# Rebalancing of DMA queues, PE and Vector work in the final combine, and the timing of the opening loads, in the GAT + MoE kernel

A Trainium2 kernel in raw Bass, reviewed for correctness before it was run.

## The reference

~~~python
import numpy as np
import jax
import jax.numpy as jnp
def _softmax(x, axis=-1):
    return jax.nn.softmax(x, axis=axis)
def _gelu(x):
    return jax.nn.gelu(x, approximate=True)
def _silu(x):
    return jax.nn.silu(x)
def _sigmoid(x):
    return jax.nn.sigmoid(x)
def _layernorm(x, axis=-1, eps=1e-05):
    m = jnp.mean(x, axis=axis, keepdims=True)
    v = jnp.var(x, axis=axis, keepdims=True)
    return (x - m) / jnp.sqrt(v + eps)
def _scatter_add(tgt, idx, src, axis=0):
    return tgt.at[idx].add(src)
def _segment_sum(src, seg, n):
    return jax.ops.segment_sum(src, seg, n)
kernel_name = 'mk_gnn_ffn_d1_gnn_r8_256db6'
def setup_inputs(seed: int=0):
    np.random.seed(seed)
    _w = jnp.asarray
    def _rec_inputs():
        import jax
        import jax.numpy as jnp
        _gk = jax.random.key(seed)
        x = -8.776e-05 + 1 * jax.random.normal(jax.random.fold_in(_gk, 1), (2500, 256), jnp.float32)
        src = jax.random.randint(jax.random.fold_in(_gk, 2), (80000,), 0, 2500, jnp.int32)
        dst = jax.random.randint(jax.random.fold_in(_gk, 3), (80000,), 0, 2500, jnp.int32)
        _o = jnp.argsort(dst, stable=True)
        src = src[_o]
        dst = dst[_o]
        return (x, src, dst)
    x, src, dst = _rec_inputs()
    def _L0_gnn_setup():
        import jax, jax.numpy as jnp
        import numpy as np
        N = 2500
        E = 80000
        F_IN = 256
        H = 4
        F_OUT = 64
        NEG_SLOPE = 0.2
        key = jax.random.key(seed)
        k = jax.random.split(key, 6)
        x = jax.random.normal(k[0], (N, F_IN), jnp.float32)
        edge_src = jax.random.randint(k[1], (E,), 0, N, jnp.int32)
        edge_dst = jax.random.randint(k[2], (E,), 0, N, jnp.int32)
        W = jax.random.normal(k[3], (H, F_IN, F_OUT), jnp.float32) * (1.0 / np.sqrt(F_IN))
        a_src = jax.random.normal(k[4], (H, F_OUT), jnp.float32) * 0.1
        a_dst = jax.random.normal(k[5], (H, F_OUT), jnp.float32) * 0.1
        return {'x': x, 'edge_src': edge_src, 'edge_dst': edge_dst, 'W': W, 'a_src': a_src, 'a_dst': a_dst}
    _L0_gnn_all = _L0_gnn_setup()
    _L0_gnn_in = {k: v for k, v in _L0_gnn_all.items() if k in ('W', 'a_src', 'a_dst')}
    del _L0_gnn_all
    def _L0_ffn_setup():
        import jax, jax.numpy as jnp
        import numpy as np
        E = 8
        K = 2
        D = 256
        H = 512
        DOUT = 256
        EPS = 1e-05
        key = jax.random.key(seed)
        ks = jax.random.split(key, 9)
        s = 0.02
        return {'x': jax.random.normal(ks[0], (4, 1024, D), jnp.float32), 'gamma': 1.0 + 0.05 * jax.random.normal(ks[1], (D,), jnp.float32), 'beta': 0.05 * jax.random.normal(ks[2], (D,), jnp.float32), 'Wr': 0.01 * jax.random.normal(ks[3], (D, E), jnp.float32), 'br': jnp.zeros((E,), jnp.float32), 'W1': s * jax.random.normal(ks[4], (E, D, H), jnp.float32), 'b1': s * jax.random.normal(ks[5], (E, H), jnp.float32), 'W2': s * jax.random.normal(ks[6], (E, H, DOUT), jnp.float32), 'b2': s * jax.random.normal(ks[7], (E, DOUT), jnp.float32)}
    _L0_ffn_all = _L0_ffn_setup()
    _L0_ffn_in = {k: v for k, v in _L0_ffn_all.items() if k in ('gamma', 'beta', 'Wr', 'br', 'W1', 'b1', 'W2', 'b2')}
    del _L0_ffn_all
    return {'x': x, 'src': src, 'dst': dst, 'L0_gnn_W': _L0_gnn_in['W'], 'L0_gnn_a_src': _L0_gnn_in['a_src'], 'L0_gnn_a_dst': _L0_gnn_in['a_dst'], 'L0_ffn_gamma': _L0_ffn_in['gamma'], 'L0_ffn_beta': _L0_ffn_in['beta'], 'L0_ffn_Wr': _L0_ffn_in['Wr'], 'L0_ffn_br': _L0_ffn_in['br'], 'L0_ffn_W1': _L0_ffn_in['W1'], 'L0_ffn_b1': _L0_ffn_in['b1'], 'L0_ffn_W2': _L0_ffn_in['W2'], 'L0_ffn_b2': _L0_ffn_in['b2']}
def reference(x, src, dst, L0_gnn_W, L0_gnn_a_src, L0_gnn_a_dst, L0_ffn_gamma, L0_ffn_beta, L0_ffn_Wr, L0_ffn_br, L0_ffn_W1, L0_ffn_b1, L0_ffn_W2, L0_ffn_b2):
    import jax
    import jax.numpy as jnp
    def _L0_gnn_ref(x, edge_src, edge_dst, W, a_src, a_dst):
        import jax, jax.numpy as jnp
        import numpy as np
        N = 2500
        E = 80000
        F_IN = 256
        H = 4
        F_OUT = 64
        NEG_SLOPE = 0.2
        h = jnp.einsum('nf,hfo->nho', x, W)
        e_s = jnp.einsum('nho,ho->nh', h, a_src)
        e_d = jnp.einsum('nho,ho->nh', h, a_dst)
        scores = jax.nn.leaky_relu(e_s[edge_src] + e_d[edge_dst], NEG_SLOPE)
        m = jax.ops.segment_max(scores, edge_dst, num_segments=N)
        m = jnp.where(jnp.isfinite(m), m, 0.0)
        ex = jnp.exp(scores - m[edge_dst])
        denom = jax.ops.segment_sum(ex, edge_dst, num_segments=N)
        alpha = ex / jnp.maximum(denom[edge_dst], 1e-09)
        msg = alpha[:, :, None] * h[edge_src]
        agg = jax.ops.segment_sum(msg, edge_dst, num_segments=N)
        return jax.nn.relu(agg).reshape(N, H * F_OUT)
    def _L0_ffn_ref(x, gamma, beta, Wr, br, W1, b1, W2, b2):
        import jax, jax.numpy as jnp
        import numpy as np
        E = 8
        K = 2
        D = 256
        H = 512
        DOUT = 256
        EPS = 1e-05
        mu = jnp.mean(x, axis=-1, keepdims=True)
        var = jnp.mean(jnp.square(x - mu), axis=-1, keepdims=True)
        xn = (x - mu) * jax.lax.rsqrt(var + EPS) * gamma + beta
        logits = jnp.einsum('bsd,de->bse', xn, Wr) + br
        top_vals, top_idx = jax.lax.top_k(logits, K)
        w = jax.nn.softmax(top_vals, axis=-1)
        w_full = jnp.einsum('bsk,bske->bse', w, jax.nn.one_hot(top_idx, E, dtype=w.dtype))
        y = jnp.zeros(x.shape[:-1] + (DOUT,), x.dtype)
        for e in range(E):
            h = jax.nn.gelu(jnp.einsum('bsd,dh->bsh', xn, W1[e]) + b1[e], approximate=False)
            y_e = jnp.einsum('bsh,hd->bsd', h, W2[e]) + b2[e]
            y = y + y_e * w_full[..., e, None]
        return y
    x = x + _L0_gnn_ref(_layernorm(x, axis=-1), src, dst, L0_gnn_W, L0_gnn_a_src, L0_gnn_a_dst)
    x = x + _L0_ffn_ref(_layernorm(x, axis=-1)[None], L0_ffn_gamma, L0_ffn_beta, L0_ffn_Wr, L0_ffn_br, L0_ffn_W1, L0_ffn_b1, L0_ffn_W2, L0_ffn_b2)[0]
    return x
_drawn_inputs = setup_inputs
def setup_inputs(seed=0):
    import zlib
    import numpy as np
    out = dict(_drawn_inputs(seed))
    spreads = {'L0_ffn_br': (0.0, 0.1)}
    factors = {'L0_ffn_gamma': 5.929, 'L0_ffn_beta': 4.756, 'L0_ffn_b1': 8.0, 'L0_ffn_b2': 4.279}
    for name, (base, spread) in spreads.items():
        noise = np.random.default_rng([zlib.crc32(name.encode()), seed]).standard_normal(out[name].shape)
        drawn = base * np.exp(spread * noise) if base else spread * noise
        out[name] = jnp.asarray(drawn.astype(out[name].dtype))
    for name, factor in factors.items():
        out[name] = (out[name] * factor).astype(out[name].dtype)
    return out
~~~

## The kernel before

This version passed the check below.

Parts that the change does not touch are left out, as marked.

~~~python
import concourse.bass as bass
from concourse import mybir
from contextlib import ExitStack
class Chain:
    def __init__(self, eng, sem):
        self.eng, self.sem, self.done, self.trip, self.per_trip, self.base = eng, sem, 0, 0, 0, 0
    def link(self, ins):
        self.done += 1
        ins.then_inc(self.sem, 1)
        self.eng.wait_ge(self.sem, self.done + self.trip * self.per_trip)
    def enter(self, trip, per_trip):
        self.trip, self.per_trip, self.base = trip, per_trip, self.done
    def leave(self, trips):
        assert self.done - self.base == self.per_trip, (self.done - self.base, self.per_trip)
        self.done = self.base + trips * self.per_trip
        self.trip, self.per_trip = 0, 0
def gat_moe_kernel(nc, x, src, dst, gnn_w, a_src, a_dst, gamma, beta, wr, br, w1, b1, w2, b2, out):
    fp32, bf16, i32 = mybir.dt.float32, mybir.dt.bfloat16, mybir.dt.int32
    ALU = mybir.AluOpType
    ACT = mybir.ActivationFunctionType
    AX = mybir.AxisListType
    P = 128
    N, F = x.shape
    H, _, FO = gnn_w.shape
    HF = H * FO
    KF = F // P
    E = src.shape[0]
    TPR = 5
    RL = TPR * P
    Q = E // RL
    assert Q * RL == E and Q <= P
    NB = (N + P - 1) // P
    LASTB = N - (NB - 1) * P
    CHUNKS = E // P
    G = (CHUNKS + 2 * NB - 1) // 2
    NT = 2 * G
    PH = 32
    NPH = (NT + PH - 1) // PH
    TG = (NPH * PH + P - 1) // P
    TABT = TG * P
    RING = 128
    AHEAD = 80
    SUB = P // PH
    KINDS = 3
    BT = 8
    GB = BT // 2
    NBAT = NT // BT
    PB = PH // BT
    assert NT % BT == 0 and CHUNKS * P == E and RING % PH == 0 and H * PH == P
    MW = HF + H
    NE, _, HID = w1.shape
    FC = HID // P
    BS = P
    TOP = 2
    NBLK = (TOP * N + NE * (BS - 1)) // BS
    EG = (N + BS - 1) // BS
    BIG = 1e38
    EPS = 1e-5
    h_tab = nc.dram_tensor("h_tab", (NB * P, MW), fp32).ap()
    ed_tab = nc.dram_tensor("ed_tab", (TABT * P + NB * P, H), fp32).ap()
    ed_parts = ed_tab[0:TABT * P, :].rearrange("(t i r) h -> i t (r h)", i=SUB, r=PH)
    ds_tab = nc.dram_tensor("ds_tab", (CHUNKS, 2 * P), i32).ap()
    rs_tab = nc.dram_tensor("rs_tab", (TABT, P), fp32).ap()
    chain_tab = nc.dram_tensor("chain_tab", (2, 1 + TABT * SUB), fp32).ap()
    z_tab = nc.dram_tensor("z_tab", (NB * P, F), fp32).ap()
    ys_tab = nc.dram_tensor("ys_tab", (TOP * NB * P + NBLK * BS, F), fp32).ap()
    NH = NBLK
    dst_rows = dst.rearrange("(q j) -> q j", q=Q)
    dst_chunks = dst.rearrange("(c p) -> c p", p=P)
    src_chunks = src.rearrange("(c p) -> c p", p=P)
    ctx = ExitStack()
    with ctx:
        def sb(name, shape, dt=fp32):
            return ctx.enter_context(nc.sbuf_tensor(name, shape, dt))
        def sem(name):
            return ctx.enter_context(nc.semaphore(name))
        psum = ctx.enter_context(nc.psum_tensor("psum", [P, 8, 512], fp32))
# ... lines 78 to 95 left out
        ends_f = early(1)
        row_here, row_next = early(RL, i32), early(RL, i32)
        row_step = early(RL + 1)
        inner = row_step[:, RL:RL + 1]
# ... lines 100 to 122 left out
        S_i, lo_i, hi_i, nt_i = (early(NB + 1, i32) for _ in range(4))
        d_off, full = early(NB), early(NB)
        tile_id, blk_of, chunk, pad, d_sub, key = (early(TG) for _ in range(6))
        chunk_i = early(TG, i32)
# ... lines 127 to 135 left out
        TB = sb("TB", [P, 2, P])
# ... lines 137 to 139 left out
        OHB = 4
        shared = sb("shared", [P, OHB * BT * P])
        dst_oh = shared[:, 0:OHB * BT * P].rearrange("p (u t d) -> p u t d", u=OHB, t=BT)
        rows = shared[0:1, 0:2 * TABT].rearrange("p (n t) -> p n t", n=2)
        acc = sb("acc", [P, NB, MW])
        acc_flat = acc[:, :, :].rearrange("p b w -> p (b w)")
        ident = sb("ident", [P, P])
        ones = sb("ones", [P, P])
# ... lines 148 to 151 left out
        KH = KINDS * H
# ... lines 153 to 172 left out
        NCOL = NE * FC + 2 * KF
# ... lines 174 to 205 left out
        FREED = (RING - PH) * MW
# ... lines 207 to 211 left out
        n_cmp = late(NE * EG).rearrange("p (e g) -> p e g", e=NE)
        blk_cmp = late(NBLK * (NE - 1)).rearrange("p (j e) -> p j e", j=NBLK)
        blk_f = late(NBLK)
        blk_e = late(NBLK, i32)[0:1, :]
        PAIRS = TOP * NB
        pos_i, lane_i, col_i = (late(PAIRS, i32) for _ in range(3))
        lane_f = late(PAIRS // 2, bf16)
        col_f, lane32 = late(PAIRS), late(PAIRS)
        pair_f = late(PAIRS)
        iota_b = late(P // 2, bf16)
        CH = 10
        assert PAIRS % CH == 0
        col_eq = late(2 * CH * NH // 2, bf16).rearrange("p (u i c) -> p u i c", u=2, i=CH)
        who_b, who_t, node_f, spare = late(NH), late(NH), late(NH), late(NH)
        node_ix, dest_ix = late(NH, i32), late(NH, i32)
        parts = [0]
        def over_x(width):
            a = x_again_flat[:, parts[0]:parts[0] + width]
            parts[0] += width
            assert parts[0] <= NB * F
            return a
        XB = 8
        YB = 4
        xs_in = over_x(XB * F).rearrange("p (u f) -> p u f", u=XB)
        xsT = over_x(2 * KF * BS).rearrange("p (u k n) -> p u k n", u=2, k=KF)
        h_rows = over_x(2 * HID).rearrange("p (u h) -> p u h", u=2)
        hT = exA_flat[:, 0:2 * FC * BS]\
            .rearrange("p (u c n) -> p u c n", u=2, c=FC)
        y_out = shared[:, 0:YB * F].rearrange("p (u f) -> p u f", u=YB)
        OUT_PARTS = ((0, 4), (4, 8), (8, 12), (12, 16), (16, 18), (18, NB))
        ON_PE = (3, 7, 11, 14, 15, 17)
        y_two = ring_flat[:, y_at:y_at + TOP * NB * F].rearrange("p (b k f) -> p b k f", b=NB, k=TOP)
        assert TOP * NB <= 2 * NE * KF * FC // 2 and y_at + TOP * NB * F <= RING * MW
        w_diag = shared[:, YB * F:YB * F + 2 * len(ON_PE) * P].rearrange("p (n k m) -> p n k m", k=TOP, m=P)
        lane_oh = shared[:, 0:PAIRS * P // 2].bitcast(bf16).rearrange("p (i n) -> p i n", i=PAIRS)
        col_oh = exA_flat[:, 0:PAIRS * NH].bitcast(bf16).rearrange("p (i s c) -> p i s c", i=PAIRS, s=2)
        assert used[0] <= RING * MW, used
        s_const, s_pool, s_dve = sem("s_const"), sem("s_pool"), sem("s_dve")
        x_in, w_in, a_in, ends_in = (sem(n) for n in ("x_in", "w_in", "a_in", "ends_in"))
        pads_set, bigs_set, ed_filled = sem("pads_set"), sem("bigs_set"), sem("ed_filled")
        row_diag, row_ends = sem("row_diag"), sem("row_ends")
        here_in, next_in = sem("here_in"), sem("next_in")
        step_made, passed_made, selected = sem("step_made"), sem("passed_made"), sem("selected")
        qb_ready, half_ready, counted, ds_put = (sem(n) for n in ("qb_ready", "half_ready", "counted", "ds_put"))
        q_copied = sem("q_copied")
        brow_in, S_diag, S_done = sem("brow_in"), sem("S_diag"), sem("S_done")
        chunks_ready, lay_in = sem("chunks_ready"), sem("lay_in")
        lay_ready, lay_T, lay_copied = sem("lay_ready"), sem("lay_T"), sem("lay_copied")
        cols_T, row_made, rows_in = sem("cols_T"), sem("row_made"), sem("rows_in")
        rs_stored, rs_in = sem("rs_stored"), sem("rs_in")
        var_ready, std_ready = sem("var_ready"), sem("std_ready")
        X_SETS = ((0, NB),)
        wext_ready = sem("wext_ready")
        xn_ready, xT_done, xT_copied, h_done, h_copied = (
            sem(n) for n in ("xn_ready", "xT_done", "xT_copied", "h_done", "h_copied"))
        h_stored = [sem(f"h_stored{u}") for u in range(2)]
        e_copied = sem("e_copied")
        start_ready, next_done, spos_ready = sem("start_ready"), sem("next_done"), sem("spos_ready")
        ed_put = sem("ed_put")
# ... lines 271 to 285 left out
        NSUM = len(sums)
# ... lines 287 to 289 left out
        SETS = ((0, 4), (4, 12), (12, NB))
        X1_SETS = ((0, 2), (2, 6), (6, 12), (12, NB))
        assert NB % 2 == 0 and SETS[-1][0] < NB - 1
        x_again_in = [sem(f"x_again_in{n}") for n in range(len(SETS))]
        lanes_known, lane_squared, lanes_made = (sem(n) for n in ("lanes_known", "lane_squared", "lanes_made"))
        z_stored, table_in, table_done, where_ready = (
            sem(n) for n in ("z_stored", "table_in", "table_done", "where_ready"))
        xT1_done, xT1_copied, logits_done = (
            sem(n) for n in ("xT1_done", "xT1_copied", "logits_done"))
        gap_ready, gap_exp, mask_ready, ranks_done, pos_ready = (
            sem(n) for n in ("gap_ready", "gap_exp", "mask_ready", "ranks_done", "pos_ready"))
        x1_made, w1_in, w2_in = (sem(n) for n in ("x1_made", "w1_in", "w2_in"))
        xs_got = [sem(f"xs_got{u}") for u in range(XB)]
        xsT_done, xsT_copied, l1_done, gelu_done, l2_done, y_ready = (
            sem(n) for n in ("xsT_done", "xsT_copied", "l1_done", "gelu_done", "l2_done", "y_ready"))
        rows_copied, hT_done = sem("rows_copied"), sem("hT_done")
        y_put = [sem(f"y_put{u}") for u in range(YB)]
        y_in = [sem(f"y_in{n}") for n in range(len(OUT_PARTS))]
        weights_ready, diag_made, summed, summed_copied = (
            sem(n) for n in ("weights_ready", "diag_made", "summed", "summed_copied"))
        combined = sem("combined")
        s_out = sem("s_out")
        block = ctx.enter_context(nc.Block())
        def numbers(engine, table, first, count, lo, hi):
            return nc.values_load_multi_w_load_instructions(
                table[0:1, first:first + count], engines=[engine], min_val=lo, max_val=hi,
                skip_runtime_bounds_check_because="counts of a path that is bounded by its construction")[1]
        NCONST = 9
        FEW = 4
        SUMS_AT = 3
        ROOT_AT = 16
        BR = 32
        assert NB + 1 <= BR
        SPREAD = Q // 16 * 16
        LAST16 = LASTB // 16 * 16
        CHUNKS16 = CHUNKS // 16 * 16
        assert 0 < LAST16 < LASTB and 0 < CHUNKS16 < CHUNKS
        LAYOUT_AT = (6, 7, 8)
        def load_results(queue, n):
            lo, hi = OUT_PARTS[n]
            whole, last = min(hi, NB - 1), (NB - 1) * P
            queue.dma_start(y_two[:, lo:whole, :, :].rearrange("p b k f -> p b (k f)"),
                            ys_tab[TOP * lo * P:TOP * whole * P, :].rearrange("(b p k) f -> p b (k f)", p=P, k=TOP))\
                 .then_inc(y_in[n], 16)
            if hi == NB:
                for a, b in ((0, LAST16), (LAST16, LASTB)):
                    queue.dma_start(y_two[a:b, NB - 1, :, :].rearrange("p k f -> p (k f)"),
                                    ys_tab[TOP * (last + a):TOP * (last + b), :].rearrange("(p k) f -> p (k f)", k=TOP))\
                         .then_inc(y_in[n], 16)
        @block.sync
        def _(sp):
            with nc.allow_non_contiguous_dma(reason="one element a row"):
                sp.dma_start(ends_i[0:Q, :], dst_rows[:, RL - 1:RL]).then_inc(ends_in, 16)
            for lo, hi in ((0, SPREAD), (SPREAD, Q)):
                sp.dma_start(row_here[lo:hi, :], dst_rows[lo:hi, :]).then_inc(here_in, 16)
            sp.wait_ge(pads_set, 1)
            full = (NB - 1) * P
            sp.dma_start(xs0[:, 0:NB - 1, :], x[0:full, :].rearrange("(b p) f -> p b f", p=P))\
              .then_inc(x_in, 16)
            for lo, hi in ((0, LAST16), (LAST16, LASTB)):
                sp.dma_start(xs0[lo:hi, NB - 1, :], x[full + lo:full + hi, :]).then_inc(x_in, 16)
            ds_rows = ds_tab.rearrange("c (n p) -> c n p", n=2)
            for n, chunks in enumerate((dst_chunks, src_chunks)):
                for lo, hi in ((0, CHUNKS16), (CHUNKS16, CHUNKS)):
                    sp.dma_start(ds_rows[lo:hi, n, :], chunks[lo:hi, :]).then_inc(ds_put, 16)
            for k in range(KF):
                sp.dma_start(w_ext[:, k, 0:HF].rearrange("p (h o) -> p h o", h=H),
                             gnn_w[:, k * P:(k + 1) * P, :].rearrange("h f o -> f h o"))\
                  .then_inc(w_in, 16)
            for s, a in enumerate((a_src, a_dst)):
                sp.dma_start(a_bc[:, s, :], a.rearrange("h o -> (h o)").partition_broadcast(P))\
                  .then_inc(a_in, 16)
            sp.wait_ge(bigs_set, 1)
            fill = ed_tab[0:NPH * PH * P, :].rearrange("(p a) h -> p (a h)", p=P)
            for n in range(H):
                sp.dma_start(fill[:, n * NPH * PH:(n + 1) * NPH * PH], bigs).then_inc(ed_filled, 16)
            for i in range(NB // 2):
                sp.wait_ge(h_copied, i + 1)
                sp.dma_start(h_tab[2 * i * P:(2 * i + 2) * P, :].rearrange("(b p) f -> p b f", p=P),
                             h_stage[:, i % 2, :, :]).then_inc(h_stored[i % 2], 16)
                if i == LAYOUT_AT[0] + 1:
                    sp.wait_ge(lay_ready, 1)
                    sp.dma_start(rs_tab.rearrange("(g p) e -> p g e", p=P), RS_rows).then_inc(rs_stored, 16)
                    sp.wait_ge(row_made, 1)
                    sp.dma_start(rows.rearrange("a n t -> a (n t)"), row_src[0:2 * TG, :]).then_inc(rows_in, 16)
# ... lines 375 to 412 left out
                load_X(f)
            def rows_of(table, first, lo, hi):
                return table[first + lo * P:first + hi * P, :].rearrange("(b p) f -> p b f", p=P)
            def load_w2(e):
                sp.dma_start(w2_all[:, e, :, :], w2[e, :, :].rearrange("(c p) f -> p c f", p=P))\
                  .then_inc(w2_in, 16)
            sp.wait_ge(batch_done, (NPH - 2) * PB)
            for n, (lo, hi) in enumerate(SETS):
                sp.dma_start(x_again[:, lo:min(hi, NB - 1), :], rows_of(x, 0, lo, min(hi, NB - 1)))\
                  .then_inc(x_again_in[n], 16)
            sp.dma_start(x_again[0:LASTB, NB - 1, :], x[full:N, :]).then_inc(x_again_in[-1], 16)
            sp.dma_start(x_again[LASTB:P, NB - 1, :], x[0:P - LASTB, :]).then_inc(x_again_in[-1], 16)
            for e in range(NE):
                sp.dma_start(w1_all[:, e, :].rearrange("p (k h) -> p k h", k=KF),
                             w1[e, :, :].rearrange("(k p) h -> p k h", p=P)).then_inc(w1_in, 16)
            for e in range(W2_FIRST):
                load_w2(e)
            sp.wait_ge(batch_done, (NPH - 1) * PB)
            for e in range(W2_FIRST, NE):
                load_w2(e)
            sp.wait_ge(turned_w, NPH)
            sp.dma_start(b2_bc.rearrange("p e f -> p (e f)"), b2.rearrange("e f -> (e f)").partition_broadcast(P))\
              .then_inc(b2_in, 16)
            for lo, hi in SETS:
                sp.wait_ge(normed, hi)
                sp.dma_start(rows_of(z_tab, 0, lo, hi), xn1[:, lo:hi, :]).then_inc(z_stored, 16)
            for u in range(YB):
                sp.wait_ge(y_put[u], 16 * ((NBLK - u + YB - 1) // YB))
            for n in range(0, len(OUT_PARTS), 2):
                load_results(sp, n)
            for lo, hi in OUT_PARTS:
                whole = min(hi, NB - 1)
                on_pe = sum(b < hi for b in ON_PE)
                sp.wait_ge(combined, hi - on_pe)
                sp.wait_ge(summed_copied, on_pe)
                sp.dma_start(rows_of(out, 0, lo, whole), acc[:, lo:whole, 0:F]).then_inc(s_out, 16)
            for lo, hi in ((0, LAST16), (LAST16, LASTB)):
                sp.dma_start(out[full + lo:full + hi, :], acc[lo:hi, NB - 1, 0:F]).then_inc(s_out, 16)
            sp.wait_ge(s_out, 16 * (len(OUT_PARTS) + 2))
        @block.gpsimd
        def _(pool):
            for m in (ident, shift, corner):
                pool.memset(m[:, :], 0.0).then_inc(s_pool, 1)
            pool.memset(ones[:, :], 1.0).then_inc(s_const, 1)
            pool.wait_ge(s_pool, 3)
            for m, base, mult, width in ((ident, 0, 1, P), (shift, -1, 1, P), (corner, P - 1, P, P)):
                pool.affine_select(out=m[:, :], in_=m[:, :], compare_op=ALU.not_equal, fill=1.0,
                                   base=base, pattern=[[-1, width]], channel_multiplier=mult)\
                    .then_inc(s_const, 1)
            for t, pattern, mult in ((iota_f, [[1, P]], 0), (pcol, [[1, 1]], 1), (p128, [[1, 1]], P),
                                     (node_id, [[P, NB]], 1), (tile_id, [[P, TG]], 1)):
                pool.iota(t[:, :], pattern=pattern, base=0, channel_multiplier=mult,
                          allow_small_or_imprecise_dtypes=True).then_inc(s_const, 1)
            pool.wait_ge(qb_ready, 1)
            pool.indirect_dma_start(
                out=brow[0:BR, :], out_offset=None, in_=dst_rows,
                in_offset=bass.IndirectOffsetOnAxis(ap=qbi[0:BR, 0:1], axis=0)).then_inc(brow_in, 16)
            pool.wait_ge(chunks_ready, 1)
            pool.wait_ge(ds_put, 64)
            for g in range(TG):
                pool.indirect_dma_start(
                    out=lay[:, g, :], out_offset=None, in_=ds_tab,
                    in_offset=bass.IndirectOffsetOnAxis(ap=chunk_i[:, g:g + 1], axis=0)).then_inc(lay_in, 16)
            pool.wait_ge(spos_ready, 1)
            pool.wait_ge(ed_filled, 16 * H)
            for b in range(NB):
# ... lines 479 to 490 left out
            for t in range(NT):
                if t % BT == 0 and t >= AHEAD:
                    pool.wait_ge(batch_done, (t - AHEAD) // BT + 1)
                pool.indirect_dma_start(
                    out=ring[:, t % RING, :], out_offset=None, in_=h_tab,
                    in_offset=bass.IndirectOffsetOnAxis(ap=srcP[:, t:t + 1], axis=0))\
                    .then_inc(gathered[t // PH % len(gathered)], 16)
            def fetch_slots(j):
                u = j % XB
# ... lines 500 to 504 left out
            def put_slots(j):
                pool.wait_ge(y_ready, j + 1)
                pool.indirect_dma_start(
                    out=ys_tab, out_offset=bass.IndirectOffsetOnAxis(ap=dest_ix[:, j:j + 1], axis=0),
                    in_=y_out[:, j % YB, :], in_offset=None).then_inc(y_put[j % YB], 16)
            pool.wait_ge(where_ready, 1)
            pool.wait_ge(z_stored, 16 * len(SETS))
            for j in range(XB):
                fetch_slots(j)
            pool.wait_ge(where_ready, 2)
            for j in range(NBLK):
                if j and j + XB - 1 < NBLK:
                    fetch_slots(j + XB - 1)
                put_slots(j)
        @block.tensor
        def _(pe):
# ... lines 521 to 535 left out
            for b in range(NB):
                select(b)
                if b == SUMS_AT:
                    pe.wait_ge(S_diag, 1)
                    pe.matmul(bank[7][:, Q:Q + NB + 1], ones[0:NB + 1, :], diagS[0:NB + 1, :],
# ... lines 541 to 628 left out
            def nodes_T(i):
# ... lines 630 to 632 left out
                for b in range(2):
                    for k in range(KF):
                        last = pe.transpose(bank[i % 2][:, (k * 2 + b) * P:(k * 2 + b + 1) * P],
                                            acc[:, 2 * i + b, k * P:(k + 1) * P], ident[:, :])
                last.then_inc(xT1_done, 1)
            def router(i):
# ... lines 639 to 715 left out
            hidden_T(0)
            for j in range(NBLK):
                if j + 2 < NBLK:
                    layer_1(j + 2)
                if j + 3 < NBLK:
                    slots_T(j + 3)
                if j + 1 < NBLK:
                    hidden_T(j + 1)
                layer_2(j)
            for _ in range(8):
                pe.matmul(bank[2], ones[:, :], xn1.rearrange("p b f -> p (b f)")[:, 0:512], start=True, stop=True)
            pe.wait_ge(diag_made, TOP * len(ON_PE))
            for n, b in enumerate(ON_PE):
                pe.wait_ge(y_in[[lo <= b < hi for lo, hi in OUT_PARTS].index(True)], 16)
                if n >= 2:
                    pe.wait_ge(summed_copied, n - 1)
                pe.matmul(bank[n % 2][:, 0:F], ident[:, :], acc[:, b, 0:HF], start=True, stop=False)
                pe.matmul(bank[n % 2][:, 0:F], w_diag[:, n, 0, :], y_two[:, b, 0, :], start=False, stop=False)
                pe.matmul(bank[n % 2][:, 0:F], w_diag[:, n, 1, :], y_two[:, b, 1, :], start=False, stop=True)\
                  .then_inc(summed, 1)
        @block.scalar
        def _(act):
            def count(b):
                act.wait_ge(selected, b + 1)
                u = 2 * (b % 3)
                act.activation(signs[:, b, :, :], psum[:, u:u + 2, 0:RL // 2], ACT.Sign,
                               bias=node_half[:, b:b + 1], accum_out=start[:, b:b + 1]).then_inc(counted, 1)
                act.activation(qn[:, b:b + 1], bank[u + 1][:, RL // 2:RL // 2 + 1], ACT.Copy).then_inc(q_copied, 1)
            def x_root(n):
                lo, hi = X_SETS[n]
                act.wait_ge(var_ready, n + 1)
                act.activation(rstd[:, lo:hi], sm1[:, lo:hi], ACT.Sqrt).then_inc(std_ready, 1)
            def turned(i):
                act.wait_ge(xT_done, i + 1)
                if i >= 2:
                    act.wait_ge(h_done, i - 1)
                act.activation(xT0[:, i % 2, :, :, :].rearrange("p b k n -> p (b k n)"), bank[i % 2],
                               ACT.Copy).then_inc(xT_copied, 1)
            for lo, hi in ((0, SPREAD), (SPREAD, Q - 1)):
                act.dma_start(row_next[lo:hi, :], dst_rows[lo + 1:hi + 1, :]).then_inc(next_in, 16)
            act.dma_start(row_next[Q - 1:Q, :], dst_rows[0:1, :]).then_inc(next_in, 16)
            act.wait_ge(s_const, NCONST)
            act.activation(first_root, ones[:, 0:1], ACT.Sqrt)
            act.wait_ge(half_ready, 1)
            for b in range(NB):
                count(b)
                if b == ROOT_AT:
                    x_root(0)
            turned(0)
            turned(1)
            def layout_copies(n):
                act.wait_ge(lay_T, n + 1)
                width = NPH * PH
                if n == 0:
                    act.activation(Dcol[:, 0:4 * P], soft, ACT.Copy).then_inc(lay_copied, 1)
                elif n == 1:
                    act.activation(Dcol[:, 4 * P:width], soft[:, 0:width - 4 * P], ACT.Copy)\
                       .then_inc(lay_copied, 1)
                    act.activation(srcP[:, 0:2 * P], soft[:, 2 * P:4 * P], ACT.Copy).then_inc(lay_copied, 1)
                else:
                    act.activation(srcP[:, 2 * P:width], soft[:, 0:width - 2 * P], ACT.Copy)\
                       .then_inc(lay_copied, 1)
            for i in range(NB // 2):
                if 1 < i + 1 < NB // 2:
                    turned(i + 1)
                act.wait_ge(h_done, i + 1)
                two = psum[:, 2 + 2 * (i % 2):4 + 2 * (i % 2), :]
                act.activation(e_node[:, 2 * i:2 * i + 2, :], two[:, :, HF:wide], ACT.Copy)\
                   .then_inc(e_copied, 1)
# ... lines 785 to 842 left out
            def root(n):
                lo, hi = SETS[n]
                act.wait_ge(var_ready, n + 1 + len(X_SETS))
                act.activation(rstd1[:, lo:hi], tmp1[:, lo:hi], ACT.Sqrt).then_inc(std_ready, 1)
            def normalise(n):
                act.wait_ge(norm_ready, n + 1)
                for b in range(*SETS[n]):
                    act.activation(xn1[:, b, :], acc[:, b, 0:HF], ACT.Identity, scale=rstd1[:, b:b + 1],
                                   bias=shift1[:, b:b + 1]).then_inc(normed, 1)
            def nodes_T(lo, hi):
# ... lines 853 to 870 left out
            act.activation(w_b, tmp1, ACT.Exp).then_inc(gap_exp, 1)
            act.wait_ge(lanes_known, 1)
            for n in range(1, PAIRS // CH, 2):
                for i in range(n * CH, (n + 1) * CH):
                    last = act.activation(lane_oh[:, i, :], iota_f[:, :], ACT.Square, scale=-1.0,
                                          bias=lane32[:, i:i + 1])
                last.then_inc(lane_squared, 1)
                act.wait_ge(lane_squared, n // 2 + 1)
                of = lane_oh[:, n * CH:(n + 1) * CH, :].rearrange("p i n -> p (i n)")
                act.activation(of, of, ACT.Relu, scale=-1.0, bias=ones[:, 0:1]).then_inc(lanes_made, 1)
            act.activation(fm[:, :], fm[:, :], ACT.Gelu)
            act.wait_ge(weights_ready, 1)
            for n, b in enumerate(ON_PE):
                for k, w in enumerate((w_a, w_b)):
                    act.activation(w_diag[:, n, k, :], ident[:, :], ACT.Copy, scale=w[:, b:b + 1]).then_inc(diag_made, 1)
            def hidden(j):
                u = j % 2
                e = act.value_load(blk_e[0:1, j:j + 1], min_val=0, max_val=NE - 1)
                if j >= 2:
                    act.wait_ge(l2_done, j - 1)
                act.wait_ge(hT_done, j + 1)
                for c in range(FC):
                    act.activation(hT[:, u, c, :], bank[4 + u][:, c * P:(c + 1) * P], ACT.Gelu,
                                   bias=b1_T[:, bass.ds(e * FC + c, 1)]).then_inc(gelu_done, 1)
            act.wait_ge(pos_ready, 1)
            act.wait_ge(b1_T_ready, 1)
            for j in range(NBLK):
                hidden(j)
            for u in range(YB):
                act.wait_ge(y_put[u], 16 * ((NBLK - u + YB - 1) // YB))
            for n in range(1, len(OUT_PARTS), 2):
                load_results(act, n)
            for n, b in enumerate(ON_PE):
                act.wait_ge(summed, n + 1)
                act.activation(acc[:, b, 0:HF], bank[n % 2][:, 0:F], ACT.Copy).then_inc(summed_copied, 1)
        @block.vector
        def _(v):
            c = Chain(v, s_dve)
            v.memset(xs0[:, NB - 1, :], 0.0).then_inc(pads_set, 1)
            v.memset(bigs, -BIG).then_inc(bigs_set, 1)
            for t in (part_ends, C):
                v.memset(t[:, :], 0.0)
            v.memset(A_row[:, 0:1], -BIG)
            v.memset(D_row[:, P:P + 1], -BIG)
            v.memset(RS_all[:, :, P:P + 1], -BIG)
            v.wait_ge(ends_in, 16)
            c.link(v.tensor_copy(ends_f[0:Q, :], ends_i[0:Q, :]))
            v.wait_ge(s_const, NCONST)
            v.tensor_scalar(diag[0:Q, :], ident[0:Q, 0:Q], ends_f[0:Q, 0:1], None, ALU.mult)\
             .then_inc(row_diag, 1)
            c.link(v.tensor_scalar(inner[0:Q, :], pcol[0:Q, :], Q - 1.5, None, ALU.is_lt))
            c.link(v.scalar_tensor_tensor(end_1[0:Q, :], ends_f[0:Q, :], 1.0, inner[0:Q, :], ALU.add, ALU.mult))
            c.link(v.tensor_scalar(end_of[0:Q, :], iota_f[0:Q, 0:NB], -float(P), end_1[0:Q, 0:1], ALU.mult, ALU.add))
            def node_passes(lo, hi):
                v.tensor_tensor(passed[0:Q, lo:hi, :], iota_f[0:Q, :].unsqueeze(1).broadcast_to([Q, hi - lo, P]),
                                end_of[0:Q, lo:hi].unsqueeze(2).broadcast_to([Q, hi - lo, P]), ALU.is_ge)\
                 .then_inc(passed_made, 1)
            node_passes(0, FEW)
            v.wait_ge(row_ends, 1)
            c.link(v.tensor_scalar(q_tmp, bank[7][:, 0:Q], p128[:, 0:1], None,
                                   ALU.is_lt, ALU.add, accum_out=qb[:, 0:1]))
            c.link(v.tensor_scalar(qbm[:, :], qb[:, :], float(Q - 1), None, ALU.min))
            v.tensor_copy(qbi[:, :], qbm[:, :]).then_inc(qb_ready, 1)
            v.wait_ge(here_in, 32)
            v.wait_ge(next_in, 48)
            v.scalar_tensor_tensor(row_step[0:Q, 0:RL], row_here[0:Q, :], inner[0:Q, 0:1], row_next[0:Q, :],
                                   ALU.mult, ALU.subtract).then_inc(step_made, 1)
            v.tensor_scalar(node_half, node_id, -0.5, None, ALU.add).then_inc(half_ready, 1)
            node_passes(FEW, NB)
            v.wait_ge(brow_in, 16)
            c.link(v.tensor_scalar(brow[0:BR, :], brow[0:BR, :], p128[0:BR, 0:1], None, ALU.is_lt, ALU.add,
                                   accum_out=cnt[0:BR, 0:1]))
# ... lines 943 to 952 left out
            c.link(v.tensor_copy(hi_c, hi_i))
            c.link(v.tensor_tensor(full, S_r[:, 1:NB + 1], S_r[:, 0:NB], ALU.is_gt))
            c.link(v.tensor_tensor(nt[:, 0:NB], hi_c[:, 1:NB + 1], lo_c[:, 0:NB], ALU.subtract))
            c.link(v.scalar_tensor_tensor(nt[:, 0:NB], nt[:, 0:NB], 1.0, full, ALU.add, ALU.mult))
            c.link(v.tensor_scalar(nt_i[:, 0:NB], nt[:, 0:NB], 1.0, None, ALU.add))
            c.link(v.tensor_scalar(hi_i[:, 0:NB], nt_i[:, 0:NB], 1, None, ALU.arith_shift_right))
# ... lines 959 to 1057 left out
            def flush(n):
                blks = numbers(mybir.EngineType.DVE, blk_i, n * GB, GB, 0, NB - 1)
                v.wait_ge(batch_done, n + 1)
                for g in range(GB):
                    a = acc[:, bass.ds(blks[g], 1), :].rearrange("p b w -> p (b w)")
                    v.tensor_tensor(a, a, sums[(n * GB + g) % NSUM][:, 0:MW], ALU.add).then_inc(flushed, 1)
                    v.wait_ge(flushed, n * GB + g + 1)
# ... lines 1065 to 1075 left out
            def weights(f):
                rs, rs_back, at = RS_all[:, f, 0:P], RS_all[:, f, 1:P + 1][:, ::-1], f * PH % RING
                tiles = min(PH, NT - f * PH)
                v.wait_ge(gathered[f % len(gathered)], 16 * (PH * (f // len(gathered)) + tiles))
                es, top = TB[:, 0, :], TB[:, 1, :]
                c.link(v.transpose(es.rearrange("p (h t) -> p h t", h=H),
# ... lines 1082 to 1123 left out
            def rescale(f):
                blk = numbers(mybir.EngineType.DVE, blk_i, f * PH // 2, 1, 0, NB - 1)[0]
                v.tensor_scalar(fac[:, :], soft[:, 0:H], 1.0, None, ALU.add).then_inc(fac_used, 1)
                v.wait_ge(fac_used, f)
                num = acc[:, bass.ds(blk, 1), 0:HF].rearrange("p b (h o) -> p (b h) o", h=H)
                den = acc[:, bass.ds(blk, 1), HF:MW].rearrange("p b h -> p (b h)")
                v.tensor_tensor(num, num, fac[:, :].unsqueeze(2).broadcast_to([P, H, FO]), ALU.mult)
                c.link(v.tensor_tensor(den, den, fac[:, :], ALU.mult))
# ... lines 1132 to 1190 left out
            v.wait_ge(batch_done, NBAT)
            c.link(v.tensor_scalar(rden, acc[:, :, HF:MW], 1e-9, None, ALU.max))
            c.link(v.reciprocal(rden, rden))
            x1_h = acc[:, :, 0:HF].rearrange("p b (h o) -> p b h o", h=H)
            x1 = acc[:, :, 0:HF]
            def sum_x(n):
                lo, hi = X1_SETS[n]
# ... lines 1198 to 1205 left out
            def stats(n):
                lo, hi = SETS[n]
                of = slice(lo, hi)
                v.wait_ge(x1_made, len(X1_SETS))
                for b in range(lo, hi):
                    last = v.bn_stats(st1[:, b, :], x1[:, b, :])
# ... lines 1212 to 1221 left out
            def scales(n):
                of = slice(*SETS[n])
                v.wait_ge(std_ready, n + 1 + len(X_SETS))
                c.link(v.reciprocal(rstd1[:, of], rstd1[:, of]))
                v.scalar_tensor_tensor(shift1[:, of], mean1[:, of], -1.0, rstd1[:, of],
                                       ALU.mult, ALU.mult).then_inc(norm_ready, 1)
            for n in range(len(X1_SETS)):
                sum_x(n)
            stats(0)
# ... lines 1231 to 1248 left out
            def each_e(t):
                return t.unsqueeze(2).broadcast_to([P, NB, NE])
            v.wait_ge(norm_ready, len(SETS))
            c.link(v.tensor_tensor(raw_off, each_e(shift1), each_b(wr_sum), ALU.mult))
            c.link(v.tensor_tensor(raw_off, raw_off, each_b(wr_off), ALU.add))
# ... lines 1254 to 1296 left out
            for n in range(PAIRS // CH):
# ... lines 1298 to 1308 left out
                v.wait_ge(table_in, n + 1)
            c.link(v.tensor_tensor(blk_cmp, n_excl[:, 1:NE].unsqueeze(1).broadcast_to([P, NBLK, NE - 1]),
                                   iota_f[:, 0:NBLK].unsqueeze(2).broadcast_to([P, NBLK, NE - 1]),
                                   ALU.is_le))
            c.link(v.tensor_reduce(blk_f, blk_cmp, AX.X, ALU.add))
# ... lines 1314 to 1339 left out
            def add_b2(j):
                e = v.value_load(blk_e[0:1, j:j + 1], min_val=0, max_val=NE - 1)
                v.wait_ge(l2_done, j + 1)
                if j >= YB:
                    v.wait_ge(y_put[j % YB], 16 * (j // YB))
                v.tensor_tensor(y_out[:, j % YB, :], bank[6 + j % 2][:, 0:F],
                                b2_bc[:, bass.ds(e, 1), :].rearrange("p e f -> p (e f)"), ALU.add)\
                 .then_inc(y_ready, 1)
# ... lines 1348 to 1357 left out
            rows_copy(1)
            for j in range(NBLK):
                if j + 2 < NBLK:
                    rows_copy(j + 2)
                if j + 3 < NBLK:
                    turned_copy(j + 3)
                add_b2(j)
            for n, (lo, hi) in enumerate(OUT_PARTS):
                v.wait_ge(y_in[n], 48 if hi == NB else 16)
                for b in range(lo, hi):
                    if b in ON_PE:
                        continue
                    row = x1[:, b, :]
                    c.link(v.scalar_tensor_tensor(row, y_two[:, b, 0, :], w_a[:, b:b + 1], row, ALU.mult, ALU.add))
                    v.scalar_tensor_tensor(row, y_two[:, b, 1, :], w_b[:, b:b + 1], row, ALU.mult, ALU.add)\
                     .then_inc(combined, 1)
_INS = ["x", "src", "dst", "L0_gnn_W", "L0_gnn_a_src", "L0_gnn_a_dst", "L0_ffn_gamma", "L0_ffn_beta",
        "L0_ffn_Wr", "L0_ffn_br", "L0_ffn_W1", "L0_ffn_b1", "L0_ffn_W2", "L0_ffn_b2"]
def kernel(**inputs):
# ... lines 1377 to 1382 left out
    for name in _INS:
        a = _np.ascontiguousarray(inputs[name])
        arrays[f"in_{name}"] = a
        args.append(nc.dram_tensor(f"in_{name}", a.shape, _mybir.dt.from_np(a.dtype), kind="ExternalInput").ap())
    x = inputs["x"]
    args.append(nc.dram_tensor("out", x.shape, _mybir.dt.from_np(_np.dtype("float32")), kind="ExternalOutput").ap())
# ... lines 1389 to 1392 left out
~~~

## The change

The change shortens both ends of the kernel. At the start, the `row_next` loads move from the ACT queue to SP, and the large `x` and table loads are held back until the small `brow` gather has landed; the segment sums and the square root are also taken earlier in the counting loop. At the end, SP loads all the expert results in new parts whose first part is small, and a seventh node block is combined on TensorE instead of VectorE. ACT stores the last partial block while SP stores the rest.

~~~diff
--- before.py
+++ after.py
@@ -237,10 +237,10 @@
         h_rows = over_x(2 * HID).rearrange("p (u h) -> p u h", u=2)
         hT = exA_flat[:, 0:2 * FC * BS]\
             .rearrange("p (u c n) -> p u c n", u=2, c=FC)
         y_out = shared[:, 0:YB * F].rearrange("p (u f) -> p u f", u=YB)
-        OUT_PARTS = ((0, 4), (4, 8), (8, 12), (12, 16), (16, 18), (18, NB))
-        ON_PE = (3, 7, 11, 14, 15, 17)
+        OUT_PARTS = ((0, 2), (2, 6), (6, 10), (10, 14), (14, 17), (17, NB))
+        ON_PE = (1, 5, 9, 12, 13, 16, 17)
         y_two = ring_flat[:, y_at:y_at + TOP * NB * F].rearrange("p (b k f) -> p b k f", b=NB, k=TOP)
         assert TOP * NB <= 2 * NE * KF * FC // 2 and y_at + TOP * NB * F <= RING * MW
         w_diag = shared[:, YB * F:YB * F + 2 * len(ON_PE) * P].rearrange("p (n k m) -> p n k m", k=TOP, m=P)
         lane_oh = shared[:, 0:PAIRS * P // 2].bitcast(bf16).rearrange("p (i n) -> p i n", i=PAIRS)
@@ -315,10 +315,10 @@
                 table[0:1, first:first + count], engines=[engine], min_val=lo, max_val=hi,
                 skip_runtime_bounds_check_because="counts of a path that is bounded by its construction")[1]
         NCONST = 9
         FEW = 4
-        SUMS_AT = 3
-        ROOT_AT = 16
+        SUMS_AT = 1
+        ROOT_AT = 15
         BR = 32
         assert NB + 1 <= BR
         SPREAD = Q // 16 * 16
         LAST16 = LASTB // 16 * 16
@@ -341,9 +341,13 @@
             with nc.allow_non_contiguous_dma(reason="one element a row"):
                 sp.dma_start(ends_i[0:Q, :], dst_rows[:, RL - 1:RL]).then_inc(ends_in, 16)
             for lo, hi in ((0, SPREAD), (SPREAD, Q)):
                 sp.dma_start(row_here[lo:hi, :], dst_rows[lo:hi, :]).then_inc(here_in, 16)
+            for lo, hi in ((0, SPREAD), (SPREAD, Q - 1)):
+                sp.dma_start(row_next[lo:hi, :], dst_rows[lo + 1:hi + 1, :]).then_inc(next_in, 16)
+            sp.dma_start(row_next[Q - 1:Q, :], dst_rows[0:1, :]).then_inc(next_in, 16)
             sp.wait_ge(pads_set, 1)
+            sp.wait_ge(brow_in, 16)
             full = (NB - 1) * P
             sp.dma_start(xs0[:, 0:NB - 1, :], x[0:full, :].rearrange("(b p) f -> p b f", p=P))\
               .then_inc(x_in, 16)
             for lo, hi in ((0, LAST16), (LAST16, LASTB)):
@@ -437,18 +441,16 @@
                 sp.wait_ge(normed, hi)
                 sp.dma_start(rows_of(z_tab, 0, lo, hi), xn1[:, lo:hi, :]).then_inc(z_stored, 16)
             for u in range(YB):
                 sp.wait_ge(y_put[u], 16 * ((NBLK - u + YB - 1) // YB))
-            for n in range(0, len(OUT_PARTS), 2):
+            for n in range(len(OUT_PARTS)):
                 load_results(sp, n)
             for lo, hi in OUT_PARTS:
                 whole = min(hi, NB - 1)
                 on_pe = sum(b < hi for b in ON_PE)
                 sp.wait_ge(combined, hi - on_pe)
                 sp.wait_ge(summed_copied, on_pe)
                 sp.dma_start(rows_of(out, 0, lo, whole), acc[:, lo:whole, 0:F]).then_inc(s_out, 16)
-            for lo, hi in ((0, LAST16), (LAST16, LASTB)):
-                sp.dma_start(out[full + lo:full + hi, :], acc[lo:hi, NB - 1, 0:F]).then_inc(s_out, 16)
             sp.wait_ge(s_out, 16 * (len(OUT_PARTS) + 2))
         @block.gpsimd
         def _(pool):
             for m in (ident, shift, corner):
@@ -750,11 +752,8 @@
                 if i >= 2:
                     act.wait_ge(h_done, i - 1)
                 act.activation(xT0[:, i % 2, :, :, :].rearrange("p b k n -> p (b k n)"), bank[i % 2],
                                ACT.Copy).then_inc(xT_copied, 1)
-            for lo, hi in ((0, SPREAD), (SPREAD, Q - 1)):
-                act.dma_start(row_next[lo:hi, :], dst_rows[lo + 1:hi + 1, :]).then_inc(next_in, 16)
-            act.dma_start(row_next[Q - 1:Q, :], dst_rows[0:1, :]).then_inc(next_in, 16)
             act.wait_ge(s_const, NCONST)
             act.activation(first_root, ones[:, 0:1], ACT.Sqrt)
             act.wait_ge(half_ready, 1)
             for b in range(NB):
@@ -895,15 +894,14 @@
             act.wait_ge(pos_ready, 1)
             act.wait_ge(b1_T_ready, 1)
             for j in range(NBLK):
                 hidden(j)
-            for u in range(YB):
-                act.wait_ge(y_put[u], 16 * ((NBLK - u + YB - 1) // YB))
-            for n in range(1, len(OUT_PARTS), 2):
-                load_results(act, n)
             for n, b in enumerate(ON_PE):
                 act.wait_ge(summed, n + 1)
                 act.activation(acc[:, b, 0:HF], bank[n % 2][:, 0:F], ACT.Copy).then_inc(summed_copied, 1)
+            act.wait_ge(combined, NB - len(ON_PE))
+            for lo, hi in ((0, LAST16), (LAST16, LASTB)):
+                act.dma_start(out[(NB - 1) * P + lo:(NB - 1) * P + hi, :], acc[lo:hi, NB - 1, 0:F]).then_inc(s_out, 16)
         @block.vector
         def _(v):
             c = Chain(v, s_dve)
             v.memset(xs0[:, NB - 1, :], 0.0).then_inc(pads_set, 1)
~~~

## The check

The check is the build for the chip, then a run in the instruction-level simulator with its race detector on. The run must end, and the outputs must be finite and agree with the reference within bounds. The ways it can end:

A. it passes
B. a data race: two accesses to the same memory (SBUF, PSUM or DRAM) that nothing orders, a PSUM bank conflict among them
C. a semaphore race: a wait that different increments can meet, or an increment or clear that is not ordered with a wait and can change what the wait sees
D. deadlock or hang: instructions wait on each other for ever, whether the build finds the cycle, the simulator stops, or the run times out
E. NaN or inf turns up in an output or on the way
F. wrong values: finite, but they differ from the reference by more than the check allows
G. a read of memory that was never written or still holds another tile's data, or an access out of bounds
H. the build refuses the kernel: no space, an operand or instruction that the hardware rules do not allow, or a check of the builder such as low-precision accumulation
I. the chip stops the program with an error

## The review, before the run

Sizes: N=2500 gives NB=20 and LASTB=68, so LAST16=64. E=80000 gives Q=125 and NT=664. `ON_PE` now has 7 blocks, and 13 remain for Vector.

**Result loads, `y_in`.** The new parts are (0,2), (2,6), (6,10), (10,14), (14,17), (17,20). `load_results` issues one DMA per part. For `hi == NB` it issues two more on the same semaphore, so `y_in[0..4]` end at 16 and `y_in[5]` ends at 48.

Vector respects this: `v.wait_ge(y_in[n], 48 if hi == NB else 16)`. TensorE does not: `pe.wait_ge(y_in[[lo <= b < hi for lo, hi in OUT_PARTS].index(True)], 16)` always waits for 16.

- The old `ON_PE` ended with block 17 in part (16,18), which had a single DMA, so 16 was the full count.
- The new parts put blocks 1, 5, 9, 12, 13 and 16 in parts 0 to 4, where 16 is still exact.
- Block 17 now falls in (17, NB), which three DMAs feed.

Those three DMAs cover blocks 17–18 on 128 partitions, block 19 on partitions 0–63, and block 19 on partitions 64–67. SP issues them back to back with no wait between them.

TensorE needs only the first DMA, the largest at 512 KiB against 128 KiB and 8 KiB. A count of 16 does not identify it, because either short DMA can supply the increments. The Trainium skill's page "DMA: Bandwidth & Descriptors" says completion on one queue is not FIFO. It also says a transfer on k engines has 16−k posted at once, so the four-partition load contributes at least 12 early. The matmuls on `y_two[:, 17, 0, :]` and `y_two[:, 17, 1, :]` may therefore run before their rows land.

No other line orders them. `summed_copied` and `diag_made` say nothing about this load, and PE waits on nothing from Vector's 48. The wait can be met by different increments, and later increments are unordered with it. The consequence is a read of `y_two` racing the DMA write.

**Output stores.** SP waits for `combined` ≥ hi − on_pe: 1, 4, 7, 9, 11, 13, which matches ascending Vector order. It waits for `summed_copied` ≥ 1, 2, 3, 5, 6, 7. ACT stores block 19 after `combined` ≥ 13, and block 19 is Vector's last. `s_out` receives 6 from SP and 2 from ACT, and the wait is for all 8×16. Safe.

**`w_diag`.** It now ends at 1024 + 14·128 = 2816 of 4096 columns in `shared`. The extra 256 columns lie past `lane_oh` (2560) and belonged only to `dst_oh` in the code shown. Vector passed `batch_done` at NBAT before it signals the weights. `diag_made` is 14 on both sides. Safe.

**PSUM in the combine.** `bank[n % 2]` is reused only after `summed_copied` ≥ n−1. The seventh turn keeps that rule. Safe.

**Odd parts moved to SP.** SP already waits for all `y_put`. That follows `y_ready` and `l2_done`, and thus the ACT gelus. Overwriting the old ring contents is as well ordered as before.

**Opening.** `row_next` still gets three increments, and Vector still waits for 48. `sp.wait_ge(brow_in, 16)` closes no visible cycle. The gather needs `qb_ready`, which needs `row_ends` and `ends_in`; the `ends_i` load is issued first. Vector's `here_in` and `next_in` loads are also issued before the wait. Pool's `ds_put` wait comes after it has issued the `brow` gather.

**`SUMS_AT` = 1, `ROOT_AT` = 15.** `S_diag` depends on `brow`, not on later selections in the visible code. Bank 7 is outside the selection banks 0–5. `x_root(0)` waits for `var_ready`. Part of Vector's path to it is not shown, which leaves a small risk of deadlock.

Block 17 uses the same identity and diagonal matmul form as the other PE blocks.

The place that deserves the least trust is TensorE's fixed 16 on `y_in[5]`. A report of the read itself would be B; the ambiguous wait is met first.

A 8%, B 21%, C 62%, D 4%, E 0.5%, F 2%, G 1%, H 1%, I 0.5%.

Forecast: C

## The result

The version failed with a semaphore race.

~~~text
SemaphoreRace: PE (I-7795) waits for semaphore $234 y_in5 >= 16, which can be met by SP (I-320) (incremented it to 16) and also by SP (I-322) (incremented it to 48): on hardware the wait may pass after either.
~~~

## The repair

A later version passed the same check. Against the failing version:

~~~diff
--- before.py
+++ after.py
@@ -722,19 +722,20 @@
                 if j + 3 < NBLK:
                     slots_T(j + 3)
                 if j + 1 < NBLK:
                     hidden_T(j + 1)
                 layer_2(j)
             for _ in range(8):
                 pe.matmul(bank[2], ones[:, :], xn1.rearrange("p b f -> p (b f)")[:, 0:512], start=True, stop=True)
             pe.wait_ge(diag_made, TOP * len(ON_PE))
             for n, b in enumerate(ON_PE):
-                pe.wait_ge(y_in[[lo <= b < hi for lo, hi in OUT_PARTS].index(True)], 16)
+                part = [lo <= b < hi for lo, hi in OUT_PARTS].index(True)
+                pe.wait_ge(y_in[part], 48 if part == len(OUT_PARTS) - 1 else 16)
                 if n >= 2:
                     pe.wait_ge(summed_copied, n - 1)
                 pe.matmul(bank[n % 2][:, 0:F], ident[:, :], acc[:, b, 0:HF], start=True, stop=False)
                 pe.matmul(bank[n % 2][:, 0:F], w_diag[:, n, 0, :], y_two[:, b, 0, :], start=False, stop=False)
                 pe.matmul(bank[n % 2][:, 0:F], w_diag[:, n, 1, :], y_two[:, b, 1, :], start=False, stop=True)\
                   .then_inc(summed, 1)
         @block.scalar
         def _(act):
             def count(b):
~~~

## Why

The faulty line is one the change did not edit: `pe.wait_ge(y_in[[lo <= b < hi for lo, hi in OUT_PARTS].index(True)], 16)`. It picks the semaphore from the part that holds block `b`, but always waits for 16. The two edited tables, `OUT_PARTS` and `ON_PE`, moved a PE block into a part for which 16 is not the total.

The number of increments comes from `load_results`. Every part issues one DMA with `.then_inc(y_in[n], 16)`. Where `hi == NB`, the loop `for a, b in ((0, LAST16), (LAST16, LASTB)):` issues two more on the same semaphore. With NB = 20, LASTB = 68 and LAST16 = 64, `y_in[0]` to `y_in[4]` end at 16 and `y_in[5]` ends at 48.

Before the change, `ON_PE` put blocks 3, 7, 11, 14, 15 and 17 in parts 0, 1, 2, 3, 3 and 4. Each of those semaphores had a single source, so 16 meant that the load was complete. After it, blocks 1, 5, 9, 12, 13, 16 and 17 fall in parts 0, 1, 2, 3, 3, 4 and 5. Only block 17, the last PE trip (n = 6), meets the part `(17, NB)`.

That makes it the only PE wait on `y_in[5]`, so it is the wait the message calls I-7795. SP issues the three loads in this order with no wait between them:

- blocks 17 and 18 on all 128 partitions;
- block 19 on partitions 0–63;
- block 19 on partitions 64–67.

The message names SP I-320, which raised the count to 16, and SP I-322, which raised it to 48. By their numbering these are most likely the first and the third load. If so, the needed load came first in the simulated order, but nothing in the program makes it so. A threshold of 16 against a total of 48 from three unordered sources does not say which load has landed.

The matmuls behind the wait read `y_two[:, 17, 0, :]` and `y_two[:, 17, 1, :]`, which of these three loads only the first writes. Vector already had the right count for the same semaphore: `v.wait_ge(y_in[n], 48 if hi == NB else 16)`.

The repair consists of two lines. `part = [lo <= b < hi for lo, hi in OUT_PARTS].index(True)` only gives the index a name. `pe.wait_ge(y_in[part], 48 if part == len(OUT_PARTS) - 1 else 16)` is the cure.

Since 48 is the sum of all three increments, it cannot be reached until every one of them is complete, the load of block 17 included. That orders the read after the write and does not merely silence the check. The price is that PE also waits for block 19's rows, which it does not use.

The rest of the change stands untouched in the version that passed: all result loads on SP, the final stores on ACT, the moved `row_next` loads, the `brow_in` wait, and the values of `SUMS_AT` and `ROOT_AT`. None of it caused the failure. Moving the odd parts from ACT to SP is not the cause either, because the three loads of the last part already shared one queue and one semaphore before.

The evidence does not show a wrong value or a reported data race on `y_two`; the only report shown is the semaphore race. Giving block 19's loads a semaphore of their own would also separate the sources; not run.

## On a chip

Yes, it could do harm: PE could multiply block 17's rows of `y_two` before the load has landed and write wrong values to that block of the output, with no error raised. This rests on the code and on the Trainium skill's "DMA: Bandwidth & Descriptors", which says that DMAs on one queue need not complete in order and that increments of transfers in flight on a shared semaphore can fill one another's count. No chip run is shown.

## The review in hindsight

The review forecast C and named the cause. The deciding step was to recompute which part each PE block falls into under the new tables, then count the DMAs that feed that part: "Block 17 now falls in (17, NB), which three DMAs feed." Setting PE's fixed 16 beside Vector's 48 on the same semaphore turned that into a fault in a line the change had not edited.

It also placed the possible read race on `y_two` behind the ambiguous wait, and the tool reported the wait. The tail and opening changes it judged safe are all present in the version that passed.

## What to carry to other kernels

When a change edits a table of parts or an assignment of work to engines, recount every wait indexed through that table, including those in lines the change leaves alone. For each semaphore that several DMAs raise with no wait between them, compare the threshold with the total of their increments that can have been issued when the wait is met: a threshold below that total does not show which of the DMAs in flight has landed, even when one queue issues them in order. If two engines wait on the same semaphore with different counts, ask why. The Trainium skill's "DMA: Bandwidth & Descriptors" gives the reason: DMA completion is not FIFO per issuing engine.
